# A change to a kernel

A Trainium2 kernel in raw Bass. Each change is traced through the code before it is run; then its result is given, and at the end why.

## The inputs

From the reference program:

~~~python
kernel_name = 'mk_conv_preact_d2_conv_nhwc128_r4_1607e8'
~~~

The reference program's inputs, by name, type and shape:

~~~text
x: float32 [1, 96, 96, 32]
L0_conv_mask: float32 [1, 96, 96]
L0_conv_ln_gamma: float32 [32]
L0_conv_ln_beta: float32 [32]
L0_conv_w_bias: float32 [4, 32]
L0_conv_wq: float32 [4, 32, 32]
L0_conv_wk: float32 [4, 32, 32]
L0_conv_wv: float32 [4, 32, 32]
L0_conv_wg: float32 [4, 32, 32]
L0_conv_bg: float32 [4, 32]
L0_conv_wo: float32 [32, 128]
L0_conv_bo: float32 [32]
L1_conv_mask: float32 [1, 96, 96]
L1_conv_ln_in_w: float32 [32]
L1_conv_ln_in_b: float32 [32]
L1_conv_a_g_w: float32 [32, 32]
L1_conv_a_g_b: float32 [32]
L1_conv_a_p_w: float32 [32, 32]
L1_conv_a_p_b: float32 [32]
L1_conv_b_g_w: float32 [32, 32]
L1_conv_b_g_b: float32 [32]
L1_conv_b_p_w: float32 [32, 32]
L1_conv_b_p_b: float32 [32]
L1_conv_g_w: float32 [32, 32]
L1_conv_g_b: float32 [32]
L1_conv_ln_out_w: float32 [32]
L1_conv_ln_out_b: float32 [32]
L1_conv_z_w: float32 [32, 32]
L1_conv_z_b: float32 [32]
~~~

## The kernel

This version passes the check below. Parts that the changes do not touch are left out, as marked.

~~~python
from contextlib import ExitStack
import concourse.bass as bass
from concourse import mybir
N = 96
C = 32
H = 4
HD = H * C
COPIES = 4
P = 128
TOKENS = N * N
GROUP = 4
BLOCKS = N // GROUP
GN = GROUP * N
CHUNKS = 4
CB = BLOCKS // CHUNKS
BODY = 8
SLOTS = 4
GATES = 3
VALUES = 2
# ... lines 20 to 25 stand in the diff
EPS = 1e-5
INF = 1e9
def triangle_kernel(nc, x, mask0, gamma0, beta0, w_bias, wq, wk, wv, wg, bg, wo, bo,
                    mask1, ln_in_w, ln_in_b, a_g_w, a_g_b, a_p_w, a_p_b, b_g_w, b_g_b, b_p_w, b_p_b,
                    g_w, g_b, ln_out_w, ln_out_b, z_w, z_b, out):
# ... lines 31 to 36 left out
    with ctx:
        def sb(name, shape, dt=f32):
            return ctx.enter_context(nc.sbuf_tensor(name, shape, dt))
        def sem(name):
            return ctx.enter_context(nc.semaphore(name))
        maps = sb("maps", [N, 3, BLOCKS, GROUP, C])
        xt = maps[:, 0]
        res = sb("res", [N, BLOCKS, GROUP, C])
        work = maps[:, 1]
        square = maps[:, 2]
        gate_sb = sb("gate_sb", [N, BLOCKS, GROUP, C])
        x_stack = sb("x_stack", [P, GROUP, BLOCKS, N], f32r)
# ... lines 49 to 63 left out
        tri_in2 = sb("tri_in2", [C, C])
        wz_in = sb("wz_in", [C, C])
        bg_col = sb("bg_col", [HD, 1])
        bg_half = sb("bg_half", [HD, 1])
        bo_row = sb("bo_row", [N, C])
# ... lines 69 to 75 stand in the diff
        mask_parts = sb("mask_parts", [N, 2, H, N])
        mask1_t = sb("mask1_t", [N, N])
        w_all = sb("w_all", [P, 3 * HD + H + 6 + C])
        w_hi = sb("w_hi", [P, 3 * HD], f32r)
        wa_st = sb("wa_st", [P, HD], f32r)
# ... lines 81 to 101 stand in the diff
        bias_lo = sb("bias_lo", [P, 2, GROUP, H, N], f32r)
        neg_max = sb("neg_max", [N, BODY, H])
        den = sb("den", [N, BODY, H])
        rden = sb("rden", [N, BODY, H])
        probs = sb("probs", [N, SLOTS, H, N])
# ... lines 107 to 111 left out
        SHARED = max(3 * BLOCKS * N, 2 * C * N + BLOCKS * N)
        shared = sb("shared", [P, SHARED])
        x_t = shared[:, 0:BLOCKS * N].rearrange("p (b j) -> p b j", j=N)
        raw_t = x_t
        centered_t = shared[:, BLOCKS * N:2 * BLOCKS * N].rearrange("p (b j) -> p b j", j=N)
        squares_t = shared[:, 2 * BLOCKS * N:3 * BLOCKS * N].rearrange("p (b j) -> p b j", j=N)
        x_parts = shared[:, BLOCKS * N:3 * BLOCKS * N].rearrange("p (t b j) -> p t b j", t=2, j=N)
        ab = shared[0:N, 0:2 * C * N].rearrange("k (t h i) -> k t h i", t=2, h=C)
        zn_t = shared[:, 2 * C * N:2 * C * N + BLOCKS * N].rearrange("p (b j) -> p b j", j=N)
        tn_t = zn_t
# ... lines 122 to 129 left out
        z_const = free[0:N, 0:HD]
        z_centering = free[:, HD:2 * HD]
        z_scaled = free[:, 2 * HD:3 * HD]
        z_centered = free[:, 3 * HD:4 * HD]
        beta_wide = free[:, 4 * HD:4 * HD + N]
# ... lines 135 to 142 stand in the diff
        banks = [psum[:, n * BANK:(n + 1) * BANK] for n in range(8)]
        bank_ug = banks[0]
        bank_v = banks[1]
        bank_w = banks[7]
        bank_stat = banks[6]
        bank_t = banks[2]
        bank_o = banks[3]
        bank_s = banks[4:8]
        x_loaded = [sem(f"x_loaded{f}") for f in range(GROUP)]
        weights_loaded = sem("weights_loaded")
        weights2_loaded = sem("weights2_loaded")
# ... lines 154 to 156 left out
        consts_made = sem("consts_made")
# ... lines 158 to 164 left out
        prep2_copied = sem("prep2_copied")
# ... lines 166 to 179 left out
        centering_ready = sem("centering_ready")
        d_done = sem("d_done")
        d_squared = sem("d_squared")
        normed = sem("normed")
        centered = sem("centered")
# ... lines 185 to 191 stand in the diff
        z_prep_mm = sem("z_prep_mm")
        z_prep_copied = sem("z_prep_copied")
        gate_scaled = sem("gate_scaled")
        const_gated = sem("const_gated")
        root_inverted = sem("root_inverted")
# ... lines 197 to 208 left out
        u_lo = sem("u_lo")
        staged = [sem(f"staged{n}") for n in range(2)]
# ... lines 211 to 213 left out
        g_ready = sem("g_ready")
# ... lines 215 to 227 left out
        proj_done = sem("proj_done")
        gates_ready = sem("gates_ready")
        ab_ready = sem("ab_ready")
        tri_done = sem("tri_done")
        tri_copied = sem("tri_copied")
        tn_ready = sem("tn_ready")
        z_done = sem("z_done")
        out_ready = sem("out_ready")
        stored = sem("stored")
# ... lines 237 to 266 stand in the diff
        def raw_bank(q, layer):
# ... lines 268 to 285 stand in the diff
            at = slice(n * CB, (n + 1) * CB)
            return eng.tensor_tensor(tri_centered[:, at], tri_t[:, at],
                                     tok[:, 1, at].unsqueeze(2).to_broadcast([N, CB, C, GROUP]), ALU.subtract)
        def scale_gates(eng, q):
            at = slice(4 * q, 4 * q + 4)
            return eng.tensor_tensor(gate_sb[:, at], gate_sb[:, at],
                                     tok[:, 3, at].unsqueeze(3).to_broadcast([N, 4, GROUP, C]), ALU.mult)
        block = ctx.enter_context(nc.Block())
        @block.sync
        def _(sp):
            for f in range(GROUP):
                sp.dma_start(xt[:, :, f, :],
                             x[0, f * BLOCKS:(f + 1) * BLOCKS].rearrange("b j c -> j b c")).then_inc(x_loaded[f], 16)
            for n, v in enumerate(norm_rows):
                sp.dma_start(norm_in[n:n + 1, :], row(v)).then_inc(weights_loaded, 16)
            sp.dma_start(mask1_in[:, :], mask1[0]).then_inc(weights2_loaded, 16)
            sp.dma_start(tri_in2[:, :], b_p_w).then_inc(weights2_loaded, 16)
            sp.dma_start(wz_in[:, :], z_w).then_inc(weights2_loaded, 16)
# ... lines 304 to 315 stand in the diff
            sp.wait_ge(transposed, QUADS)
            sp.wait_ge(biased, CHUNKS)
            for t in range(2):
                sp.dma_start(mask_flat[t * GROUP:(t + 1) * GROUP],
                             mask_parts[:, t].rearrange("i h k -> i (h k)")).then_inc(mask_spread, 16)
            sp.wait_ge(bias_copied, QUADS)
            for h in range(H):
# ... lines 323 to 333 stand in the diff
                        sp.dma_start(
                            u_st[k * C:(k + 1) * C, p].bitcast(f32).rearrange("c h f k -> c h (f k)"),
                            u_split[:, p, t].bitcast(f32)).then_inc(staged[p], 16)
            def step_sp(r, m):
                if m % GROUP or not live(r, m + GROUP):
                    return
                g = group(r, m) + 1
                need(sp, scores_done, GROUP * (g - 1))
                stage(g, par(m + GROUP))
                if m == 0 and live(r, BODY + GROUP * (FIRST_STACK - 2)):
                    need(sp, stacked_more, 16 * COPIES * r)
                    stack(2 * r + FIRST_STACK, 2, stacked_more)
            sp.wait_ge(stacked, 16 * COPIES)
# ... lines 347 to 353 stand in the diff
                for f in range(GROUP):
                    sp.dma_start(out[0, f * BLOCKS:(f + 1) * BLOCKS][at].rearrange("b j c -> j b c"),
                                 square[:, at, f, :]).then_inc(stored, 16)
            sp.wait_ge(stored, 16 * STORES * GROUP)
        @block.gpsimd
        def _(pool):
# ... lines 360 to 366 left out
            for n, at in enumerate(zeros):
                pool.memset(at, 0.0).then_inc(zeroed, 1)
                pool.wait_ge(zeroed, n + 1)
            pool.wait_ge(weights_loaded, WEIGHT_DMAS)
            over_heads = mask_v[:, None, :].to_broadcast([N, H, N])
            pool.tensor_scalar(mask_v[:, :], mask_in[:, :], -1.0, INF, ALU.add, ALU.mult).then_inc(mask_split, 1)
# ... lines 373 to 379 left out
            for n in range(CHUNKS):
                rows = slice(n * CB, (n + 1) * CB)
                pool.tensor_tensor(res[:, rows], xt[:, rows], bo_row[:, None, None, :].to_broadcast([N, CB, GROUP, C]),
                                   ALU.add).then_inc(biased, 1)
            def normalise(r, m):
                if not live(r, m):
                    return
                pool.wait_ge(rden_ready, BODY * r + m + 1)
# ... lines 388 to 417 stand in the diff
        @block.scalar
        def _(act):
            act.dma_start(mask_in[:, :], mask0[0]).then_inc(weights_loaded, 16)
            act.dma_start(wq_in[:, :, :], wq.rearrange("h d c -> d h c")).then_inc(weights_loaded, 16)
            act.dma_start(wk_in[:, :, :], wk.rearrange("h d c -> d h c")).then_inc(weights_loaded, 16)
# ... lines 423 to 427 left out
            act.dma_start(bo_row[:, :], row(bo).to_broadcast([N, C])).then_inc(weights_loaded, 16)
            def raw_copy(q, layer):
                act.wait_ge(raw_transposed, QUADS * layer + q + 1)
                act.activation(raw_t[:, 4 * q:4 * q + 4].rearrange("p b j -> p (b j)"),
                               banks[raw_bank(q, layer)][:, 0:GN], ACT.Copy,
# ... lines 433 to 435 left out
            def norm_front(layer):
                for q in range(layer and RAW_EARLY, QUADS):
# ... lines 438 to 441 left out
                act.activation(squares_t, raw_t, ACT.Square, bias=stat[:, QUADS + 1:QUADS + 2],
                               accum_out=stat[:, QUADS + 2:QUADS + 3]).then_inc(chan_squared, 1)
# ... lines 444 to 446 left out
                act.activation(stat[:, QUADS + 4:QUADS + 5], stat[:, QUADS + 3:QUADS + 4],
                               ACT.Sqrt).then_inc(root_ready, 1)
                for q in range(QUADS):
                    act.wait_ge(d_done, QUADS * layer + q + 1)
                    act.activation(work[:, 4 * q:4 * q + 4].rearrange("j b f c -> j (b f c)"),
                                   banks[q][0:N, :], ACT.Square).then_inc(d_squared, 1)
# ... lines 453 to 460 left out
            def first_weights():
                act.wait_ge(weights_loaded, WEIGHT_DMAS)
                act.activation(wq_in[:, :, :], wq_in[:, :, :], ACT.Copy, scale=float(C) ** -0.5).then_inc(wq_scaled, 1)
                act.activation(w_wide[0:H], wb_in[:, :].unsqueeze(2).to_broadcast([H, C, GROUP]), ACT.Copy)
                act.activation(norm_wide[:, :, :], norm_in[:, :].unsqueeze(2).to_broadcast([6, C, GROUP]),
                               ACT.Copy).then_inc(widened, 1)
            def first_copies():
                act.wait_ge(prep_mm, 1)
                act.activation(w_all[:, :], bank_w[:, 0:W_ALL], ACT.Copy).then_inc(prep_copied, 1)
                act.wait_ge(weights2_loaded, WEIGHT2_DMAS)
                act.activation(w_wide2, wz_in[:, :].unsqueeze(2).to_broadcast([C, C, GROUP]),
                               ACT.Copy).then_inc(widened, 1)
            def second_diagonals(f):
# ... lines 474 to 476 left out
                if f == GROUP - 1:
                    act.activation(mask1_t[:, :], bank_w[0:N, C:C + N], ACT.Copy).then_inc(prep2_copied, 1)
# ... lines 479 to 484 left out
            act.activation(w_all[:, 0:PW + 2], bank_w[:, 0:PW + 2], ACT.Copy).then_inc(tri_stack_copied, 1)
            act.wait_ge(consts_made, CONSTS)
            act.wait_ge(prep_copied, 1)
            for f in range(GROUP):
                act.activation(wb_diag[:, :, f], w_all[:, 3 * HD:3 * HD + H], ACT.Copy, scale=members[:, f:f + 1])
            act.activation(gb[:, :], w_all[:, 3 * HD + H:3 * HD + H + 6], ACT.Copy).then_inc(scales_ready, 1)
            act.wait_ge(scales_ready, 1)
            for b in range(QUADS + BIAS_AFTER):
                if b < QUADS:
                    act.wait_ge(transposed, b + 1)
                    act.activation(x_t[:, 4 * b:4 * b + 4, :].rearrange("p b j -> p (b j)"), banks[6 + b % 2][:, 0:GN],
                                   ACT.Identity, scale=gb[:, 0:1], bias=gb[:, 1:2]).then_inc(x_t_ready, 1)
                if b >= BIAS_AFTER:
                    q = b - BIAS_AFTER
                    act.wait_ge(bias_mm, q + 1)
                    act.activation(bias_t[:, 4 * q:4 * q + 4, :].rearrange("p b j -> p (b j)"),
                                   banks[q][0:GROUP * H, 0:GN], ACT.Copy).then_inc(bias_copied, 1)
# ... lines 502 to 504 left out
            def step_act(r, m):
                if not live(r, m):
                    if BODY * r + m - N < RAW_EARLY:
                        raw_copy(BODY * r + m - N, 1)
                    return
                s = BODY * r + m
                act.wait_ge(max_ready, s + 1)
                need(act, t_done, s + 1 - SLOTS)
                for h in range(H):
                    e = act.activation(probs[:, m % SLOTS, h], bank_s[m % 4][0:N, h * N:(h + 1) * N],
                                       ACT.Exp, bias=neg_max[:, m, h:h + 1], accum_out=den[:, m, h:h + 1])
                e.then_inc(exp_done, 1)
                if m % GROUP == 3 and live(r, m + U_AHEAD * GROUP):
                    act.wait_ge(staged[par(m + GROUP)], 16 * STAGED * uses(r, m + GROUP))
# ... lines 519 to 521 left out
            def gate_of(g, p):
                act.wait_ge(g_done, g + 1)
                act.activation(g_sb[:, p].rearrange("p i q -> p (i q)"), bank_ug[:, 0:GN], ACT.Tanh,
                               scale=0.5, bias=bg_half[:, 0:1]).then_inc(g_ready, 1)
            high_part(0, 0)
            act.activation(bg_half[:, :], bg_col[:, :], ACT.Copy, scale=0.5)
            act.activation(wo_t[:, :], w_all[:, 3 * HD + H + 6:W_ALL], ACT.Copy, scale=0.5)
            high_part(1, 1)
            act.wait_ge(bias_ready, 1)
            act.activation(bias_lo[0:N, 1], bias_lo[0:N, 0, 0:1].bitcast(f32).to_broadcast([N, GROUP, H, N]),
# ... lines 532 to 538 stand in the diff
            def zn_copy(q):
                act.wait_ge(transposed, QUADS + q + 1)
                act.activation(zn_t[:, 4 * q:4 * q + 4, :].rearrange("p b j -> p (b j)"), banks[6 + q % 2][:, 0:GN],
# ... lines 542 to 557 stand in the diff
                               banks[4 + b % 4][0:N, 0:GN].rearrange("p (h f b) -> p h f b", h=GROUP, f=GROUP),
                               ACT.Copy).then_inc(tri_copied, 1)
            for q in range(QUADS):
                act.wait_ge(block_t, q + 1)
                act.activation(tn_t[:, 4 * q:4 * q + 4, :].rearrange("p b j -> p (b j)"), banks[q % 4][:, 0:GN],
# ... lines 563 to 574 left out
        def _(dve):
# ... lines 576 to 580 left out
            def split(dst, hi, src, lows):
                return dve.scalar_tensor_tensor(dst, hi.bitcast(f32), lows, src, ALU.mult, ALU.add)
            for k in range(COPIES):
                dve.memset(lo_w[k * C:(k + 1) * C, :], -1.0 if k >= COPIES // 2 else 0.0)
            link(dve.memset(ones_r[:, :].bitcast(f32), 0.0))
            link(dve.memset(tri_b[:, :].bitcast(f32), 0.0))
            link(dve.memset(ones_r[0:2, :].bitcast(f32), 1.0))
            dve.wait_ge(ident_made, 1)
            link(dve.tensor_copy(ident_r[:, :], ident[:, 0:N]))
            dve.tensor_reduce(members[:, :], ident[:, :].rearrange("p (c f) -> p f c", f=GROUP), AX.X,
                              ALU.add).then_inc(consts_made, 1)
            dve.tensor_reduce(per_member[:, :], ident[:, :].rearrange("p (f c) -> p f c", f=GROUP), AX.X, ALU.add)
            link(dve.tensor_reduce(per_channel[:, :], ident[:, :].rearrange("p (f c) -> p c f", f=GROUP), AX.X, ALU.add))
            link(dve.tensor_scalar(per_member[:, :], per_member[:, :], 1.0 / C, None, ALU.mult))
            dve.tensor_scalar(averaging[:, :, :], per_channel[:, None, :].to_broadcast([P, GROUP, C]), 1.0 / TOKENS,
# ... lines 596 to 602 stand in the diff
            def norm_front(src, layer):
                def by_channel(n):
                    return stat[:, QUADS + n:QUADS + n + 1]
                dve.wait_ge(raw_copied, QUADS * (layer + 1))
                dve.tensor_reduce(by_channel(0), stat[:, 0:QUADS], AX.X, ALU.add).then_inc(chan_total, 1)
                dve.wait_ge(chan_mm, 2 * layer + 1)
                dve.tensor_scalar(by_channel(1), bank_stat[:, 0:1], -1.0, None, ALU.mult).then_inc(mean_ready, 1)
# ... lines 610 to 615 left out
                dve.tensor_scalar(centering_r[:, :, :], centering[:, :, :], by_channel(5), None,
                                  ALU.mult).then_inc(centering_ready, 1)
# ... lines 618 to 621 left out
                for q in range(QUADS):
                    at = slice(4 * q, 4 * q + 4)
                    dve.wait_ge(d_squared, QUADS * layer + q + 1)
                    ins = dve.tensor_reduce(tok[:, 0, at], by_layer(work, layer)[:, at].rearrange("j b c f -> j b f c"),
# ... lines 626 to 628 left out
                for q in range(QUADS):
                    at = slice(4 * q, 4 * q + 4)
                    if layer:
                        dve.tensor_tensor(square[:, at],
                                          banks[q][0:N, :].rearrange("j (b f c) -> j b f c", c=C, f=GROUP),
                                          tok[:, 3, at].unsqueeze(3).to_broadcast([N, 4, GROUP, C]),
                                          ALU.mult).then_inc(normed, 1)
                    else:
                        dve.tensor_tensor(by_blocks(square)[:, at],
                                          banks[q][0:N, :].rearrange("j (b c f) -> j b c f", c=C, f=GROUP),
                                          tok[:, 3, at].unsqueeze(2).to_broadcast([N, 4, C, GROUP]),
                                          ALU.mult).then_inc(normed, 1)
            def inverse_root(before):
                dve.tensor_scalar(tok[:, 1], tok[:, 0], 1.0 / C, EPS, ALU.mult, ALU.add).then_inc(var_ready, 1)
                dve.wait_ge(root_ready, before + 1)
                link(dve.reciprocal(tok[:, 3], tok[:, 2]))
            def z_preparation():
                dve.scalar_tensor_tensor(z_centering.rearrange("p (c f) -> p c f", f=GROUP),
                                         members[:, None, :].to_broadcast([P, C, GROUP]), -1.0 / C,
                                         ident[:, :].rearrange("p (c f) -> p c f", f=GROUP), ALU.mult, ALU.add)
                dve.tensor_scalar(z_scaled, tri_z[:, :, :].rearrange("p f c -> p (f c)"), gb[:, 4:5], None, ALU.mult)
                dve.tensor_copy(beta_wide, gb[:, 5:6].to_broadcast([P, N])).then_inc(z_prepared, 1)
            def weight_stacks():
                dve.wait_ge(prep_copied, 1)
                link(dve.tensor_copy(w_hi[:, :], w_all[:, 0:3 * HD]))
                for n, dst in enumerate((wa_st, wv_st, wg_st)):
                    to = dst[:, :] if n else dst[:, :].rearrange("p (c h) -> p h c", h=H)
                    hi, w = (t[:, n * HD:(n + 1) * HD] for t in (w_hi, w_all))
# ... lines 657 to 659 left out
            def chunk(n):
                return slice(n * CB, (n + 1) * CB)
            def tri_deviations():
# ... lines 663 to 670 left out
                dve.tensor_scalar(tok[:, 1], tok[:, 3], 1.0 / C, None, ALU.mult).then_inc(tri_mean_ready, 1)
# ... lines 672 to 679 left out
                dve.tensor_scalar(tok[:, 1], tok[:, 0], 1.0 / C, EPS, ALU.mult, ALU.add).then_inc(var_ready, 1)
# ... lines 681 to 684 left out
            for b in range(QUADS):
                at = slice(4 * b, 4 * b + 4)
                dve.wait_ge(x_t_ready, b + 1)
                link(dve.tensor_copy(x_parts[:, 0, at, :].bitcast(f32r), x_t[:, at, :]))
                dve.tensor_tensor(x_parts[:, 1, at, :].bitcast(f32r), x_t[:, at, :], x_parts[:, 0, at, :],
                                  ALU.subtract).then_inc(parts_ready, 1)
            dve.wait_ge(weights2_loaded, WEIGHT2_DMAS)
            link(dve.tensor_copy(rows_hi[:, :], rows_in[:, :]))
            split(tri_b[0:2, :], rows_hi[:, :], rows_in[:, :], lo_row[:, 0:1]).then_inc(rows_split, 1)
            def low_part(g, p):
                dve.wait_ge(u_hi, g + 1)
                dve.tensor_tensor(u_split[:, p, 1], bank_ug[:, 0:GN], u_split[:, p, 0].bitcast(f32),
                                  ALU.subtract).then_inc(u_lo, 1)
# ... lines 698 to 705 left out
            dve.tensor_copy(bias_lo[0:N, 0, 1:GROUP],
                            bias_lo[0:N, 0, 0:1].bitcast(f32).to_broadcast([N, GROUP - 1, H, N])).then_inc(bias_ready, 1)
            def minus_max(r, m):
                dve.wait_ge(scores_done, BODY * r + m + 1)
                dve.tensor_reduce(neg_max[:, m % BODY, :],
                                  bank_s[m % 4][0:N, 0:H * N].rearrange("p (h k) -> p h k", h=H),
                                  AX.X, ALU.max, negate=True).then_inc(max_ready, 1)
            def step_dve(r, m):
                s = BODY * r + m
# ... lines 715 to 719 left out
                if n == 1 and live(r, m):
                    g = group(r, m)
                    dve.wait_ge(v_done, g + 1)
                    need(dve, pv_done, GROUP * g - GROUP)
                    dve.tensor_copy(v_sb[0:N, par(m)].rearrange("p i c -> p (i c)"),
                                    bank_v[0:N, :]).then_inc(v_ready, 1)
# ... lines 726 to 734 stand in the diff
                    need(dve, pv_done, s - T_BEHIND - 1)
                    dve.tensor_copy(probs_t[0:N, (m - T_BEHIND) % 2].rearrange("p h q -> p (h q)"),
                                    bank_t[0:N, 0:H * N]).then_inc(t_ready, 1)
                if live(r, m - 1):
                    dve.wait_ge(exp_done, s)
                    at = (m - 1) % BODY
                    dve.reciprocal(rden[:, at, :], den[:, at, :]).then_inc(rden_ready, 1)
                if n == 3 and live(r, m - GROUP):
                    g, p = group(r, m - GROUP), par(m - GROUP)
                    dve.wait_ge(pv_done, GROUP * g + GROUP)
                    dve.wait_ge(g_ready, g + 1)
                    dve.scalar_tensor_tensor(o_sb[:, p].rearrange("p i q -> p (i q)"),
# ... lines 747 to 761 stand in the diff
            for q in range(QUADS):
                at = slice(4 * q, 4 * q + 4)
                dve.wait_ge(z_done, q + 1)
                need(dve, gate_scaled, q)
                link(dve.tensor_tensor(square[:, at],
                                       z_bank(q)[0:N, :].rearrange("p (b f c) -> p b f c", f=GROUP, c=C),
                                       gate_sb[:, at], ALU.mult))
                dve.tensor_tensor(square[:, at], square[:, at], res[:, at], ALU.add).then_inc(out_ready, 1)
        @block.tensor
        def _(pe):
            pe.wait_ge(ident_made, 1)
            def fourfold(bank, at, w, moving):
                for k in range(COPIES):
                    mm = pe.matmul(bank[k * C:(k + 1) * C, at], w, moving, start=True, stop=True)
                return mm
            def wide(w):
                return w.rearrange("p c f -> p (c f)")
            def raw_transposes(src, q, layer):
                for n in range(4):
                    mm = pe.transpose(banks[raw_bank(q, layer)][:, n * N:(n + 1) * N],
                                      src[:, 4 * q + n].rearrange("j f c -> j (f c)"), ident[0:N, 0:N])
                mm.then_inc(raw_transposed, 1)
            def norm_front(src, layer):
                for q in range(layer and RAW_EARLY, QUADS):
# ... lines 786 to 788 left out
                pe.matmul(bank_stat[:, 0:1], mean, stat[:, QUADS:QUADS + 1], start=True, stop=True).then_inc(chan_mm, 1)
# ... lines 790 to 792 left out
                pe.matmul(bank_stat[:, 1:2], mean, stat[:, QUADS + 2:QUADS + 3],
# ... lines 794 to 797 left out
                for q in range(QUADS):
                    for n in range(4):
                        to = banks[q][0:N, n * HD:(n + 1) * HD]
                        if layer:
                            mm = pe.matmul(to.rearrange("j (f c) -> j f c", f=GROUP), centered_t[:, 4 * q + n, :],
                                           centering_r[:, :, :].rearrange("p c f -> p f c"), start=True, stop=True)
                        else:
                            mm = pe.matmul(to, centered_t[:, 4 * q + n, :],
                                           centering_r[:, :, :].rearrange("p c f -> p (c f)"), start=True, stop=True)
                    mm.then_inc(d_done, 1)
                if layer:
                    pe.wait_ge(z_prepared, 1)
# ... lines 810 to 816 stand in the diff
                need(pe, read, q - 1)
                if layer and q == 1:
                    pe.wait_ge(z_prep_copied, 1)
                for n in range(4):
                    src = (square[:, 4 * q + n].rearrange("p f c -> p (f c)") if layer else
                           by_blocks(square)[:, 4 * q + n].rearrange("p c f -> p (c f)"))
                    mm = pe.transpose(banks[6 + q % 2][:, n * N:(n + 1) * N], src, ident[0:N, 0:N])
                mm.then_inc(transposed, 1)
            def first_weights():
                pe.wait_ge(weights_loaded, WEIGHT_DMAS)
                pe.wait_ge(wq_scaled, 1)
                for h in range(H):
                    fourfold(bank_w, slice(h * C, (h + 1) * C), wk_in[:, h, :], wq_in[:, h, :])
                fourfold(bank_w, slice(HD, 2 * HD), wv_in[:, :], ident[:, :])
                fourfold(bank_w, slice(2 * HD, 3 * HD), wg_in[:, :], ident[:, :])
# ... lines 832 to 840 left out
            pe.wait_ge(consts_made, CONSTS)
# ... lines 842 to 844 left out
            pe.wait_ge(prep2_copied, 1)
            fourfold(bank_w, slice(0, HD), tri_in[:, :], ident[:, :])
            fourfold(bank_w, slice(HD, PW), tri_in2[:, :], ident[0:C, 0:C])
            fourfold(bank_w, slice(PW, PW + 2), norm_in[:, :], ident[0:6, 2:4]).then_inc(tri_stack_mm, 1)
            pe.wait_ge(tri_stack_copied, 1)
            for b in range(QUADS + BIAS_AFTER - 1):
                if b < QUADS:
                    block_transposes(b, 0, x_t_ready)
                q = b - BIAS_AFTER + 1
                if q >= 0:
                    pe.wait_ge(x_t_ready, q + 1)
                    if not q:
                        pe.wait_ge(scales_ready, 1)
                    pe.matmul(banks[q][0:GROUP * H, 0:GN], wb_diag[:, :, :].rearrange("p h f -> p (h f)"),
# ... lines 859 to 865 stand in the diff
                pe.matmul(bank_ug[:, 0:GN], wa_st[:, :], x_block(g), start=True, stop=True).then_inc(u_done, 1)
            def scores_of(r, m):
                g, p, i = group(r, m), par(m), m % GROUP
                if i == 0:
# ... lines 870 to 876 stand in the diff
                          start=False, stop=True).then_inc(scores_done, 1)
            def step_pe(r, m):
                s = BODY * r + m
# ... lines 880 to 886 stand in the diff
                if n == 0 and live(r, m):
# ... lines 888 to 901 stand in the diff
                                       start=True, stop=True)
# ... lines 903 to 909 stand in the diff
                    if m > GROUP:
                        pe.wait_ge(stacked_more, 16 * COPIES * (r + 1))
                    if live(r, m - 2 - Y_AFTER):
                        pe.wait_ge(y_added, group(r, m - 2 - Y_AFTER) + 1)
                    u_projection(group(r, m) + U_AHEAD)
                if live(r, m - T_BEHIND):
                    pe.wait_ge(probs_ready, s - T_BEHIND + 1)
                    need(pe, t_ready, s - T_BEHIND)
                    for h in range(H):
                        mm = pe.transpose(bank_t[0:N, h * N:(h + 1) * N], probs[:, (m - T_BEHIND) % SLOTS, h, :],
                                          ident[0:N, 0:N])
                    mm.then_inc(t_done, 1)
                if live(r, m - PV_BEHIND):
# ... lines 923 to 925 left out
                    if i == 0:
                        pe.wait_ge(v_ready, g + 1)
                        need(pe, o_ready, g)
                    for h in range(H):
                        mm = pe.matmul(bank_o[h * C:(h + 1) * C, i * N:(i + 1) * N],
                                       v_sb[:, p, i, h * C:(h + 1) * C], probs_t[:, j % 2, h, :],
                                       start=True, stop=True)
                    mm.then_inc(pv_done, 1)
# ... lines 934 to 936 left out
            u_projection(1)
            pe.wait_ge(zeroed, ZEROED)
            pe.wait_ge(bias_ready, 1)
            scores_of(0, 0)
            pe.wait_ge(bias_ready, 2)
# ... lines 942 to 971 stand in the diff
                    h = b * GROUP + n
                    mm = pe.matmul(banks[4 + b % 4][0:N, n * N:(n + 1) * N], ab[:, 1, h, :], ab[:, 0, h, :],
                                   start=True, stop=True)
                mm.then_inc(tri_done, 1)
            pe.wait_ge(tri_copied, TRI_BANKS)
            for q in range(QUADS + Z_AFTER):
                if q < QUADS:
                    need(pe, tn_ready, q - 3)
                    for n in range(4):
                        mm = pe.transpose(banks[q % 4][:, n * N:(n + 1) * N],
                                          tri_t[:, 4 * q + n].rearrange("p c f -> p (c f)"), ident[0:N, 0:N])
                    mm.then_inc(block_t, 1)
                z = q - Z_AFTER
                if z >= 0:
                    pe.wait_ge(tn_ready, z + 1)
                    for n in range(4):
                        mm = pe.matmul(z_bank(z)[0:N, n * HD:(n + 1) * HD], tn_t[:, 4 * z + n, :], z_centered,
                                       start=True, stop=True)
                    mm.then_inc(z_done, 1)
# ... lines 991 to 1010 left out
~~~

## The check

Each version is built for the chip and then run in the instruction-level simulator with its race detector on. The run must end, and the outputs must be finite and agree with the reference within bounds. A version can fail by a data race, a semaphore race, a deadlock, NaN or inf, wrong values, a read of memory that it has not written, or a refusal by the build. The simulator fills memory that was never written with NaN and refuses most reads of bytes that still belong to an earlier tile. The race detector takes semaphore waits and drains, with what follows from them, as order. Queue order serves between TensorE's matmuls and transposes, except in the row-tile case below; on another engine it does not order a compute instruction's write after an earlier compute instruction's read, whatever the distance. It also counts as data races, when nothing orders them, two engines on one PSUM bank and 32-partition quadrant, reads included; two matmuls from different row tiles of one tiling mode into one bank and quadrant; and two Pool instructions in which different Q7 cores both read or both write the same 16 partitions, the cores being counted from each operand's start partition. A wait on an engine's compute instruction covers its earlier compute instructions. Most reads of SBUF or PSUM bytes last written under another tensor's name are refused, padding included.

## Change 1, to the kernel above

~~~diff
--- before.py
+++ after.py
@@ -20,6 +20,8 @@
 PW = (GATES + VALUES) * C
 BANK = 512
 QUADS = BLOCKS // 4
+TRIO = 3
+SETS = BLOCKS // TRIO
 TRI_BANKS = C // GROUP
 FIRST_STACK = 4
 STORES = 3
@@ -69,7 +71,7 @@
         norm_in = sb("norm_in", [6, C])
         norm_wide = sb("norm_wide", [6, C, GROUP])
         gb = sb("gb", [P, 6])
-        rows_in = sb("rows_in", [2, C])
+        rows_in = sb("rows_in", [2, PW + C])
         mask_in = sb("mask_in", [N, N])
         mask1_in = sb("mask1_in", [N, N])
         mask_v = sb("mask_v", [N, N])
@@ -81,21 +83,19 @@
         wv_st = sb("wv_st", [P, HD], f32r)
         wg_st = sb("wg_st", [P, HD], f32r)
         table = sb("table", [1, 4])
-        bias_rows = sb("bias_rows", [P, PW])
-        ones = sb("ones", [P, N])
         members = sb("members", [P, GROUP])
         wb_diag = sb("wb_diag", [P, H, GROUP])
         w_wide = sb("w_wide", [H, C, GROUP])
         wo_t = sb("wo_t", [HD, C])
         tri_z = sb("tri_z", [P, GROUP, C])
-        tri_b = sb("tri_b", [P, C], f32r)
-        rows_hi = sb("rows_hi", [2, C], f32r)
+        tri_b = sb("tri_b", [P, PW + C], f32r)
+        rows_hi = sb("rows_hi", [2, PW + C], f32r)
         lo_row = sb("lo_row", [2, 1])
         ones_r = sb("ones_r", [P, N], f32r)
         stat = sb("stat", [P, QUADS + 6])
         tok = sb("tok", [N, 4, BLOCKS, GROUP])
+        masked = sb("masked", [N, 2, GROUP, TRIO, VALUES * C])
         u_split = sb("u_split", [P, 2, 2, GN], f32r)
-        xs = sb("xs", [P, 2, GROUP, N], f32r)
         u_st = sb("u_st", [P, 2, H, GROUP, N], f32r)
         pair_bias = sb("pair_bias", [N, H, N])
         bias_hi = sb("bias_hi", [P, H, N], f32r)
@@ -135,8 +135,7 @@
         gate_const = v_sb[0:N].rearrange("j s i c -> j s (i c)").rearrange("j s (b f c) -> j s b f c", f=GROUP, c=C)
         mask_flat = maps[0:2 * GROUP].rearrange("p t b f c -> p (t b f c)").rearrange(
             "p (b n) -> p b n", b=BLOCKS)
-        gates_ab, masked = (probs.rearrange("j s h k -> j (s h k)")[:, t * 3 * HD * VALUES:(t + 1) * 3 * HD * VALUES]
-                            .rearrange("j (s f c) -> j s f c", s=3, f=GROUP) for t in range(2))
+        gates_ab = probs.rearrange("j s h k -> j (s h k)").rearrange("j (s f b c) -> j s f b c", s=2, f=GROUP, b=TRIO)
         bias_t = gate_sb[0:GROUP * H].rearrange("p b f c -> p (b f c)")[:, 0:BLOCKS * N].rearrange(
             "p (b j) -> p b j", j=N)
         psum = ctx.enter_context(nc.psum_tensor("psum", [P, 8 * BANK], f32))
@@ -185,7 +184,7 @@
         squared = sem("squared")
         tri_stack_mm = sem("tri_stack_mm")
         tri_stack_copied = sem("tri_stack_copied")
-        gates_masked = sem("gates_masked")
+        values_masked = sem("values_masked")
         tri_mean_ready = sem("tri_mean_ready")
         last_centered = sem("last_centered")
         z_prepared = sem("z_prepared")
@@ -237,30 +236,25 @@
         def row(v):
             return v.rearrange("(o c) -> o c", o=1)
         def need(eng, s, value):
-            if not isinstance(value, int) or value > 0:
+            if value > 0:
                 eng.wait_ge(s, value)
         tri_weights = [a_g_w, b_g_w, g_w, a_p_w]
-        tri_biases = [a_g_b, b_g_b, g_b, a_p_b, b_p_b]
+        tri_biases = [a_g_b, b_g_b, g_b, a_p_b, b_p_b, z_b]
         norm_rows = [gamma0, beta0, ln_in_w, ln_in_b, ln_out_w, ln_out_b]
         S_AHEAD, T_BEHIND, PV_BEHIND = 2, 3, 4
         U_AHEAD = 3
         Y_AFTER = 2 * GROUP + 1
         STEPS = N - GROUP + Y_AFTER + 2
         def live(r, m):
-            return 0 <= BODY * r + m < N if isinstance(r, int) else True
+            return 0 <= BODY * r + m < N
         def group(r, m):
             return r * (BODY // GROUP) + m // GROUP
         def par(m):
             return (m // GROUP) % 2
         def uses(r, m):
             return r + m // BODY + 1
-        def run_steps(eng, step):
-            for m in range(BODY):
-                step(0, m)
-            with eng.Fori(1, N // BODY - 2) as r:
-                for m in range(BODY):
-                    step(r, m)
-            for s in range(N - 2 * BODY, STEPS):
+        def run_steps(step):
+            for s in range(STEPS):
                 step(s // BODY, s % BODY)
         BIAS_AFTER = 3
         RAW_EARLY = 4
@@ -268,18 +262,20 @@
             return (q + 4 * layer) % 8
         ZN_AHEAD = 4
         Z_AFTER = 2
-        CONST_EARLY = 3
         W_ALL = 3 * HD + H + 6 + C
-        CONSTS = 5
-        STAGED = 6
+        CONSTS = 4
+        STAGED = 5
         ZEROED = 4
         WEIGHT_DMAS = 16 * (9 + len(norm_rows))
-        WEIGHT2_DMAS = 16 * (4 + len(tri_weights) + len(tri_biases))
-        def projection_bank(b, f):
-            return GROUP * (b % 2) + f
-        def projections(b, at):
-            n = projection_bank(b, 0)
-            return psum[0:N, n * BANK:(n + GROUP) * BANK].rearrange("p (f x) -> p f x", f=GROUP)[:, :, at]
+        WEIGHT2_DMAS = 16 * (3 + len(tri_weights) + len(tri_biases))
+        def projection_bank(n, f):
+            return banks[GROUP * (n % 2) + f]
+        def projections(n, at):
+            first = GROUP * (n % 2)
+            outs = psum[0:N, first * BANK:(first + GROUP) * BANK].rearrange("p (f x) -> p f x", f=GROUP)[:, :, 0:TRIO * PW]
+            return outs.rearrange("p f (b c) -> p f b c", b=TRIO)[:, :, :, at]
+        def trio(n):
+            return slice(TRIO * n, TRIO * n + TRIO)
         def z_bank(q):
             return banks[4 + q] if q < 4 else banks[q - 2]
         def center_chunk(eng, n):
@@ -304,12 +300,11 @@
             for n, w in enumerate(tri_weights):
                 sp.dma_start(tri_in[n * C:(n + 1) * C, :], w).then_inc(weights2_loaded, 16)
             for n, v in enumerate(tri_biases):
-                sp.dma_start(bias_rows[0:P:C, n * C:(n + 1) * C], row(v).to_broadcast([GROUP, C])).then_inc(weights2_loaded, 16)
-            sp.dma_start(rows_in[:, :], row(z_b).to_broadcast([2, C])).then_inc(weights2_loaded, 16)
+                sp.dma_start(rows_in[:, n * C:(n + 1) * C], row(v).to_broadcast([2, C])).then_inc(weights2_loaded, 16)
             def stack(at, blocks, done):
                 for k in range(COPIES):
-                    sp.dma_start(x_stack[k * C:(k + 1) * C, :, bass.ds(at, blocks), :].bitcast(f32).rearrange("c f b j -> c f (b j)"),
-                                 x_parts[:, k % 2, bass.ds(at, blocks), :].rearrange("p b j -> p (b j)")).then_inc(done, 16)
+                    sp.dma_start(x_stack[k * C:(k + 1) * C, :, at:at + blocks, :].bitcast(f32).rearrange("c f b j -> c f (b j)"),
+                                 x_parts[:, k % 2, at:at + blocks, :].rearrange("p b j -> p (b j)")).then_inc(done, 16)
             sp.wait_ge(parts_ready, FIRST_STACK // 4)
             stack(0, FIRST_STACK, stacked)
             sp.wait_ge(mask_split, 3)
@@ -323,11 +318,8 @@
                 sp.dma_start(pair_bias[:, h, :], bias_t[h * GROUP:(h + 1) * GROUP]).then_inc(bias_spread, 16)
             sp.wait_ge(zeroed, ZEROED)
             def stage(g, p):
-                sp.dma_start(xs[:, p].bitcast(f32),
-                             x_stack[:, :, bass.ds(g, 1), :].rearrange("p f b j -> p f (b j)").bitcast(f32)
-                             ).then_inc(staged[p], 16)
                 sp.dma_start(bias_lo[N:N + 2, p].bitcast(f32).rearrange("t f h k -> t f (h k)"),
-                             mask_flat[:, bass.ds(g, 1), :]).then_inc(staged[p], 16)
+                             mask_flat[:, g:g + 1, :]).then_inc(staged[p], 16)
                 for t, split_done in enumerate((u_hi, u_lo)):
                     sp.wait_ge(split_done, g + 1)
                     for k in (2 * t, 2 * t + 1):
@@ -347,7 +339,7 @@
             sp.wait_ge(mask_spread, 32)
             stage(0, 0)
             sp.wait_ge(parts_ready, QUADS)
-            run_steps(sp, step_sp)
+            run_steps(step_sp)
             for n in range(STORES):
                 at = slice(n * BLOCKS // STORES, (n + 1) * BLOCKS // STORES)
                 sp.wait_ge(out_ready, (n + 1) * QUADS // STORES)
@@ -388,30 +380,19 @@
                 pool.tensor_tensor(probs[:, m % SLOTS], probs[:, m % SLOTS],
                                    rden[:, m, :].unsqueeze(2).to_broadcast([N, H, N]),
                                    ALU.mult).then_inc(probs_ready, 1)
-            run_steps(pool, normalise)
-            pool.wait_ge(prep2_copied, 1)
-            for b in range(BLOCKS):
-                pool.wait_ge(gates_ready, 2 * b + 1)
-                need(pool, ab_ready, b - 2)
-                pool.tensor_tensor(masked[:, b % 3], gates_ab[:, b % 3],
-                                   mask1_t[:, :].rearrange("p (f b) -> p f b", f=GROUP)[:, :, b:b + 1]
-                                   .to_broadcast([N, GROUP, VALUES * C]), ALU.mult).then_inc(gates_masked, 1)
+            run_steps(normalise)
             pool.wait_ge(z_prep_copied, 1)
-            pool.wait_ge(gates_ready, 2 * BLOCKS)
-            def gate_constant(q):
+            for q in range(QUADS):
                 at = slice(4 * q, 4 * q + 4)
+                pool.wait_ge(gates_ready, 2 * -(-(4 * q + 4) // TRIO))
                 constant = z_const.rearrange("j (f c) -> j f c", f=GROUP)[:, None, :, :].to_broadcast([N, 4, GROUP, C])
                 pool.tensor_tensor(gate_const[:, q % 2], gate_sb[:, at], constant, ALU.mult).then_inc(const_gated, 1)
                 pool.wait_ge(const_gated, 2 * q + 1)
                 pool.tensor_tensor(res[:, at], res[:, at], gate_const[:, q % 2], ALU.add).then_inc(const_gated, 1)
                 pool.wait_ge(const_gated, 2 * q + 2)
-            for q in range(CONST_EARLY):
-                gate_constant(q)
             pool.wait_ge(tri_mean_ready, 1)
             for n in range(CHUNKS // 2, CHUNKS):
                 center_chunk(pool, n).then_inc(last_centered, 1)
-            for q in range(CONST_EARLY, QUADS):
-                gate_constant(q)
             pool.wait_ge(root_inverted, 1)
             for q in range(1, QUADS):
                 scale_gates(pool, q).then_inc(gate_scaled, 1)
@@ -532,7 +513,7 @@
                            ACT.Copy).then_inc(bias_copy, 1)
             act.wait_ge(staged[0], 16 * STAGED)
             high_part(2, 0)
-            run_steps(act, step_act)
+            run_steps(step_act)
             load_table(2, ACT.Sqrt)
             norm_front(1)
             load_table(3, ACT.Sigmoid)
@@ -542,16 +523,15 @@
                                ACT.Identity, scale=w_all[:, PW:PW + 1], bias=w_all[:, PW + 1:PW + 2]).then_inc(zn_ready, 1)
             for q in range(ZN_AHEAD):
                 zn_copy(q)
-            for b in range(BLOCKS):
-                if b == 1:
+            for n in range(SETS):
+                if n == 1:
                     for q in range(ZN_AHEAD, QUADS):
                         zn_copy(q)
-                act.wait_ge(proj_done, b + 1)
-                need(act, gates_masked, b - 2)
-                act.activation(gates_ab[:, b % 3],
-                               projections(b, slice(0, VALUES * C)), ACT.Sigmoid).then_inc(gates_ready, 1)
-                act.activation(gate_sb[:, b],
-                               projections(b, slice(VALUES * C, GATES * C)), ACT.Sigmoid).then_inc(gates_ready, 1)
+                act.wait_ge(values_masked, n + 1)
+                need(act, ab_ready, n - 1)
+                act.activation(gates_ab[:, n % 2], projections(n, slice(0, VALUES * C)), ACT.Sigmoid).then_inc(gates_ready, 1)
+                act.activation(gate_sb[:, trio(n)].rearrange("j b f c -> j f b c"),
+                               projections(n, slice(VALUES * C, GATES * C)), ACT.Sigmoid).then_inc(gates_ready, 1)
             for b in range(TRI_BANKS):
                 act.wait_ge(tri_done, b + 1)
                 act.activation(tri_t[:, :, b * GROUP:(b + 1) * GROUP, :].rearrange("p b h f -> p h f b"),
@@ -596,7 +576,6 @@
                               None, ALU.mult).then_inc(consts_made, 1)
             dve.tensor_tensor(centering[:, :, :], ident[:, :].rearrange("p (f c) -> p c f", f=GROUP),
                               per_member[:, None, :].to_broadcast([P, C, GROUP]), ALU.subtract).then_inc(consts_made, 1)
-            dve.memset(ones[:, :], 1.0).then_inc(consts_made, 1)
             dve.tensor_scalar(lo_row[:, :], ident[0:2, 1:2], -1.0, None, ALU.mult)
             link(dve.memset(ident_r[N:P, :].bitcast(f32), 0.0))
             dve.memset(ident_r[N:N + 2, :].bitcast(f32), 1.0).then_inc(consts_made, 1)
@@ -726,9 +705,9 @@
                 if n == 2 and live(r, m - 1 - Y_AFTER):
                     g = group(r, m - 1 - Y_AFTER)
                     dve.wait_ge(y_done, g + 1)
-                    dve.wait_ge(g_ready, min(g + 3, BLOCKS) if isinstance(r, int) else g + 3)
+                    dve.wait_ge(g_ready, min(g + 3, BLOCKS))
                     dve.wait_ge(biased, CHUNKS)
-                    rows = res[:, bass.ds(g, 1)].rearrange("p b f c -> p (b f c)")
+                    rows = res[:, g:g + 1].rearrange("p b f c -> p (b f c)")
                     dve.tensor_tensor(rows, bank_ug[0:N, GN:BANK], rows, ALU.add).then_inc(y_added, 1)
                 if live(r, m - T_BEHIND):
                     dve.wait_ge(t_done, s - T_BEHIND + 1)
@@ -747,15 +726,21 @@
                                              g_sb[:, p].rearrange("p i q -> p (i q)"), 1.0, bank_o[:, 0:GN],
                                              ALU.add, ALU.mult).then_inc(o_ready, 1)
             minus_max(0, 0)
-            run_steps(dve, step_dve)
+            run_steps(step_dve)
             dve.wait_ge(y_added, BLOCKS)
             norm_front(res, 1)
-            for b in range(BLOCKS):
-                dve.wait_ge(gates_ready, 2 * b + 2)
-                dve.wait_ge(gates_masked, b + 1)
-                dve.tensor_tensor(ab.rearrange("k t h (f b) -> k f (t h) b", f=GROUP)[:, :, :, b],
-                                  projections(b, slice(GATES * C, PW)), masked[:, b % 3],
-                                  ALU.mult).then_inc(ab_ready, 1)
+            dve.wait_ge(prep2_copied, 1)
+            mask_rows = mask1_t[:, :].rearrange("p (f b) -> p f b", f=GROUP)
+            for n in range(SETS):
+                dve.wait_ge(proj_done, n + 1)
+                need(dve, ab_ready, n - 1)
+                dve.tensor_tensor(masked[:, n % 2], projections(n, slice(GATES * C, PW)),
+                                  mask_rows[:, :, trio(n)].unsqueeze(3).to_broadcast([N, GROUP, TRIO, VALUES * C]),
+                                  ALU.mult).then_inc(values_masked, 1)
+                dve.wait_ge(values_masked, n + 1)
+                dve.wait_ge(gates_ready, 2 * n + 1)
+                dve.tensor_tensor(ab.rearrange("k t h (f b) -> k f b (t h)", f=GROUP)[:, :, trio(n)],
+                                  masked[:, n % 2], gates_ab[:, n % 2], ALU.mult).then_inc(ab_ready, 1)
             tri_deviations()
             dve.wait_ge(const_gated, 2 * QUADS)
             link(scale_gates(dve, 0))
@@ -810,7 +795,7 @@
                     z_weights = tri_z[:, :, :].rearrange("p f c -> p (f c)")
                     pe.matmul(bank_w[:, 0:HD], z_centering, z_scaled, start=True, stop=True)
                     pe.matmul(bank_w[0:N, HD:2 * HD], ones_r[:, :],
-                              tri_b[:, None, :].to_broadcast([P, GROUP, C]), start=True, stop=False)
+                              tri_b[:, None, PW:PW + C].to_broadcast([P, GROUP, C]), start=True, stop=False)
                     pe.matmul(bank_w[0:N, HD:2 * HD], beta_wide, z_weights, start=False, stop=True).then_inc(z_prep_mm, 1)
             def block_transposes(q, layer, read):
                 pe.wait_ge(normed, QUADS * layer + q + 1)
@@ -859,7 +844,7 @@
                               x_t[:, 4 * q:4 * q + 4, :].rearrange("p b j -> p (b j)"),
                               start=True, stop=True).then_inc(bias_mm, 1)
             def x_block(g):
-                return x_stack[:, :, bass.ds(g, 1), :].rearrange("p f b j -> p f (b j)")
+                return x_stack[:, :, g:g + 1, :].rearrange("p f b j -> p f (b j)")
             def u_projection(g):
                 need(pe, u_lo, g)
                 need(pe, g_ready, g - 2)
@@ -870,7 +855,7 @@
                     pe.wait_ge(staged[p], 16 * STAGED * uses(r, m))
                 need(pe, exp_done, BODY * r + m - 3)
                 scores = bank_s[m % 4][0:N, 0:H * N]
-                pe.matmul(scores, xs[:, p, i, :], u_st[:, p, :, i, :], start=True, stop=False)
+                pe.matmul(scores, x_stack[:, i, g, :], u_st[:, p, :, i, :], start=True, stop=False)
                 pe.matmul(scores, ident_r[:, :], bias_hi[:, :, :].rearrange("p h k -> p (h k)"),
                           start=False, stop=False)
                 pe.matmul(scores, ident_r[:, :], bias_lo[:, p, i].rearrange("p h k -> p (h k)"),
@@ -880,7 +865,7 @@
                 n = m % GROUP
                 if live(r, m + S_AHEAD):
                     scores_of(r, m + S_AHEAD)
-                if isinstance(r, int) and N <= s < N + RAW_EARLY:
+                if N <= s < N + RAW_EARLY:
                     pe.wait_ge(exp_done, s - 3)
                     pe.wait_ge(y_added, 4 * (s - N) + 4)
                     raw_transposes(res, s - N, 1)
@@ -888,14 +873,14 @@
                     g, p = group(r, m), par(m)
                     need(pe, v_ready, g)
                     for i in range(GROUP):
-                        mm = pe.matmul(bank_v[0:N, i * HD:(i + 1) * HD], xs[:, p, i, :], wv_st[:, :],
+                        mm = pe.matmul(bank_v[0:N, i * HD:(i + 1) * HD], x_stack[:, i, g, :], wv_st[:, :],
                                        start=True, stop=True)
                     mm.then_inc(v_done, 1)
                 if n == 1 and live(r, m - Y_AFTER):
                     g, p = group(r, m - Y_AFTER), par(m - Y_AFTER)
                     pe.wait_ge(o_ready, g + 1)
-                    pe.wait_ge(u_lo, min(g + 5, BLOCKS) if isinstance(r, int) else g + 5)
-                    pe.wait_ge(g_ready, min(g + 2, BLOCKS) if isinstance(r, int) else g + 2)
+                    pe.wait_ge(u_lo, min(g + 5, BLOCKS))
+                    pe.wait_ge(g_ready, min(g + 2, BLOCKS))
                     need(pe, y_added, g)
                     for i in range(GROUP):
                         mm = pe.matmul(bank_ug[0:N, GN + i * C:GN + (i + 1) * C], o_sb[:, p, i, :], wo_t[:, :],
@@ -903,7 +888,7 @@
                     mm.then_inc(y_done, 1)
                 if n == 1 and live(r, m):
                     g = group(r, m)
-                    pe.wait_ge(u_lo, min(g + 3, BLOCKS) if isinstance(r, int) else g + 3)
+                    pe.wait_ge(u_lo, min(g + 3, BLOCKS))
                     need(pe, g_ready, g)
                     pe.matmul(bank_ug[:, 0:GN], wg_st[:, :], x_block(g), start=True, stop=True).then_inc(g_done, 1)
                 if n == 3 and live(r, m + U_AHEAD * GROUP):
@@ -942,30 +927,31 @@
             scores_of(0, 1)
             u_projection(2)
             pe.wait_ge(bias_copy, 1)
-            run_steps(pe, step_pe)
+            run_steps(step_pe)
             pe.wait_ge(y_added, BLOCKS)
             norm_front(res, 1)
-            def project(b):
-                need(pe, ab_ready, b - 1)
+            def project(n):
+                need(pe, gates_ready, 2 * (n - 1))
                 for f in range(GROUP):
-                    pe.matmul(banks[projection_bank(b, f)][0:N, 0:PW], ones[f * C:f * C + 1, :],
-                              bias_rows[f * C:f * C + 1, :], start=True, stop=False)
-                for f in range(GROUP):
-                    at = slice(f * C, (f + 1) * C)
-                    mm = pe.matmul(banks[projection_bank(b, f)][0:N, 0:PW], zn_t[at, b, :], w_all[at, 0:PW],
-                                   start=False, stop=True)
+                    pe.matmul(projection_bank(n, f)[0:N, 0:TRIO * PW], ones_r[:, :],
+                              tri_b[:, None, 0:PW].to_broadcast([P, TRIO, PW]), start=True, stop=False)
+                for b in range(TRIO):
+                    for f in range(GROUP):
+                        at = slice(f * C, (f + 1) * C)
+                        mm = pe.matmul(projection_bank(n, f)[0:N, b * PW:(b + 1) * PW], zn_t[at, TRIO * n + b, :],
+                                       w_all[at, 0:PW], start=False, stop=b == TRIO - 1)
                 mm.then_inc(proj_done, 1)
             for q in range(ZN_AHEAD):
                 block_transposes(q, 1, zn_ready)
-            for b in range(BLOCKS):
-                if b == 0:
+            for n in range(SETS):
+                if n == 0:
                     pe.wait_ge(zn_ready, 1)
-                if b == 1:
+                if n == 1:
                     for q in range(ZN_AHEAD, QUADS):
                         block_transposes(q, 1, zn_ready)
                     pe.wait_ge(zn_ready, QUADS)
-                project(b)
-            pe.wait_ge(ab_ready, BLOCKS)
+                project(n)
+            pe.wait_ge(ab_ready, SETS)
             for b in range(TRI_BANKS):
                 need(pe, tri_copied, b - 3)
                 for n in range(GROUP):
~~~

### Trace

1. Hunks in order.
 - TRIO = 3 and SETS = 8 are added.
 - `rows_in`, `rows_hi` and `tri_b` widen from 32 to 192 columns. `bias_rows`, `ones` and `xs` go; `masked` becomes its own tensor [N,2,4,3,64].
 - `gates_ab` becomes all of `probs` in two slots.
 - `gates_masked` is replaced by `values_masked`.
 - `live`, `need` and `run_steps` lose the register loop.
 - CONSTS goes 5 to 4, STAGED 6 to 5, and WEIGHT2_DMAS is recounted.
 - `projection_bank`/`projections` now pack three blocks per bank.
 - SP: biases load into `rows_in`, and `stage` loses one DMA.
 - Pool: the masking loop goes, and the constant loop waits per quad.
 - ACT: it reads gates per set.
 - DVE: it masks values, then multiplies by gates.
 - PE: scores and v read `x_stack`, `project` takes a set, and the wait before the triangle matmuls becomes `ab_ready, SETS`.

2. Counts. PW = 5·32 = 160.
 - WEIGHT2 DMAs: `mask1_in`, `tri_in2` and `wz_in` make 3, plus 4 weights and 6 biases = 13. Before: 4+4+5 = 13.
 - CONSTS: `members`, `averaging`, `centering` and `ident_r` = 4; the removed memset was the fifth.
 - STAGED: one `bias_lo` DMA plus 2·2 into `u_st` = 5.
 - All agree.

3. Space. Per partition `masked` adds 2·4·3·64·4 = 6144 B and the three widened tensors add 640 B each, 1920 B in all. Removed are 640 + 384 + 3072 = 4096 B. Net growth is 3968 B. Several allocations (lines 49 to 63, 107 to 111) are left out, so the total cannot be formed; a small risk of refusal remains.

4. Does unrolling change any step? STEPS = 96−4+9+2 = 103. The old form ran steps 0 to 7, then r from 1 below 10, then 80 to 102: the same steps. For r = 1, m = 1, `live(1, -8)` gives 0, live; m = 2 gives `live(1, -8)`, also live. The `n ==` conditions keep m = 0 (index −1) from mattering. The middle of the run is unchanged.

5. Who orders `x_stack` before PE's new reads? Scores of group g come after `u_projection(g)` on the same queue, and that already reads block g. At r=0, m=7, PE waits `stacked_more` ≥ 64, which covers blocks 4 and 5, and projects group 4. The last stack is at r=9, blocks 22 and 23, awaited with 640 at r=9, m=7. `x_stack[:, i, g, :]` holds what `xs[:, p, i, :]` held. Later stacks write other blocks. Ordered.

6. Bias through `tri_b`. The memset zeroes all 192 columns; rows 0 and 1 then get src and src − hi, since `lo_row` is 0 and −1. With `ones_r` 1 on rows 0 to 1 and 0 below, the product is the bias. z_b sits at 160:192, matching `PW:PW + C`. The z preparation reads `tri_b` earlier on PE, and its matmuls wait on DVE work issued after the split. The values are right.

7. Accumulation in one bank. The start matmul writes columns 0:480 (1920 B of 2048 B) and sets the bits there. The three block matmuls then add on disjoint 160-column ranges without clearing. Per the Trainium skill's PSUM page, a matmul without `first_mm` adds where the bit is set, so the bias survives. Could different row tiles meet in one bank? Row tile f writes only bank f of the set; the bias matmul uses all 128 rows, another mode. No conflict is shown.

8. Reuse of banks by `project`. n=0 takes banks 0 to 3, n=1 banks 4 to 7. `need(pe, gates_ready, 2 * (n - 1))`: n=2 waits 2, so both ACT reads of set 0 are done. ACT itself waited `values_masked` ≥ 1, so DVE's read of those banks is done too. n=7 waits 12, meaning sets 0 to 5, and set 5 was the previous user of banks 4 to 7. Within a set DVE reads first, then ACT. Good throughout the loop.

9. Slots. At n=2 ACT writes `gates_ab` slot 0 after `ab_ready` ≥ 1, and DVE writes `masked` slot 0 after the same value; both old readers are finished. DVE's own read after write on `masked` has `values_masked, n + 1`. The shapes are all [96,4,3,64], and the `(t h)` grouping in `ab` has uniform stride 96. `mask1_t` is covered by `prep2_copied`.

10. Pool's constant loop. q=0 waits 4 (sets 0 and 1, blocks 0 to 5) and reads blocks 0 to 3. q=5 waits 16, all sets. `v_sb` is idle by then, because `gates_ready` follows PE's projections. Closed.

11. The hand-over to the triangle matmuls. Is every reader of the last set's banks finished when PE overwrites them? Set 7 has n % 2 = 1, so banks 4 to 7. Its ACT reads are two: the value gates, raising `gates_ready` to 15, then `act.activation(gate_sb[:, trio(n)]..., projections(n, slice(VALUES * C, GATES * C)), ...)`, raising it to 16. DVE waits `dve.wait_ge(gates_ready, 2 * n + 1)` = 15 and then raises `ab_ready` to 8. PE passes `pe.wait_ge(ab_ready, SETS)` and, with `need(pe, tri_copied, b - 3)` idle for b = 0 to 3, writes `banks[4 + b % 4]`: banks 4, 5, 6, 7, partitions 0 to 95.

12. Does anything else carry 16 to PE before that? The last `project` waited only 12. Pool waits 16, but its `const_gated` leads to DVE after `tri_deviations`, not back to these matmuls. The first `tri_copied` comes from ACT after `tri_done`, so it protects only b ≥ 4. The previous code had DVE wait `2 * b + 2`, which covered both reads; the new value drops the second. The ACT read of columns 64:96 of each block in banks 4 to 7 is therefore unordered with PE's writes of columns 0:384.

13. Could timing hide it? DVE's multiply is 768 elements per partition, ACT's second read 384, so ACT usually finishes first and the values may come out right. The detector counts waits, not durations. The Trainium skill's PSUM page makes a TensorE write beside a ScalarE read in one bank and quadrant a collision.

14. Ranking: the missing order at set 7 holds on every schedule, since no wait in the printed lines supplies it. Space is only a possible fault. The forecast is a data race on PSUM banks 4 to 7 between ACT's last gate read and the first triangle matmuls.

Verdict before the run: it fails with a data race (chance of passing: 6 in 100).

### Result

The version failed with a data race.

~~~text
PsumBankConflict: PSUM bank conflict (core 0): PE WRITE(psum) and the earlier Activation READ(psum) both use PSUM bank 4, partitions 0-31, and nothing orders them: the earlier instruction is Activation instruction #530 and engine PE is only synchronized with Activation instructions through #529.
Prior Instruction I-1477 : ACT Activation out=[dt.float32@gate_sb_set+2688:[[3072, 96], [32, 4], [128, 3], [1, 32]]] in=[dt.float32@psum_set+2112:[[4096, 96], [512, 4], [160, 3], [1, 32]], 0, 1, 0] func=ActivationFunctionType.Sigmoid  update:S[gates_ready]++1
Current Instruction I-5113 :  PE Matmult wait:S[ab_ready]>=8 out=[dt.float32@psum_set+2048:[[4096, 96], [1, 96]]] in=[dt.float32@shared_set:[[8448, 96], [1, 96]], dt.float32@shared_set+3072:[[8448, 96], [1, 96]]] start_tensor_calc=True stop_tensor_calc=True tile_size=(128, 128) tile_position=(0, 0) 
~~~

## Trying a fix

Steps 11 and 12 found this. Activation #530 reads `psum_set+2112`, column 64 of bank 4, and writes `gate_sb_set+2688`, block 21, so it is set 7's second gate read; #529 is the first. The PE Matmult carries only `ab_ready>=8`. PE must also wait for `gates_ready` 16.

~~~diff
--- before.py
+++ after.py
@@ -953,4 +953,5 @@
                 project(n)
             pe.wait_ge(ab_ready, SETS)
+            pe.wait_ge(gates_ready, 2 * SETS)
             for b in range(TRI_BANKS):
                 need(pe, tri_copied, b - 3)
~~~

ACT raises `gates_ready` twice in each of 8 sets, so 16 is reached and includes the read of columns 64:96 in each block of banks 4 to 7. Nothing ACT does before that depends on a triangle matmul, so no deadlock arises. The kept `ab_ready` wait still covers `ab`. The build already passed, so space is settled; a second fault hidden behind the first in the unprinted lines is the remaining risk. Chance of passing: 88 in 100.

The patched version passed the check.

The patched version passed, though it was not run on a chip. The pass bears out the forecast: no second fault showed. The patch cures the fault, since count 16 includes ACT's last bank read, and the kept `ab_ready` wait still guards `ab`. It gives up only an overlap of that read with the first triangle matmuls. Restoring `2 * n + 2` in DVE's wait would also supply the order, while holding each set's multiply for the second read.

## Why change 1 failed

The deciding rule is that two engines on one PSUM bank and quadrant need order between them. The check states it, and the Trainium skill's PSUM page makes a TensorE write overlapping a ScalarE read a hardware error with wrong reads. Before the change, DVE's wait for `2 * b + 2` covered both ACT reads. A chip is exposed whenever the two overlap; whether they overlap there was not tested.

The trace in hindsight. The forecast was right. Step 11 decided it with the count 15 against 16, and step 12 closed the other ways by which 16 might reach PE. The space doubt in steps 3 and 14 is settled, since the version built and ran; the 3968 B recount holds. Steps 5 and 6 rest partly on left-out lines, the first `u_projection` call and where `z_preparation()` is called, and the patched version's pass agrees with both. Step 13's timing estimate remains a guess, not run.

To carry over. When a change lowers a semaphore threshold that a consumer passes on, as from `2 * b + 2` to `2 * n + 1`, check for every later writer of the memory behind it, here the PSUM banks, that every earlier read is still ordered before it, at the loop's exit as well as inside it.
